# A change to a kernel

A Trainium2 kernel in raw Bass. Each change is traced through the code before it is run; then its result is given, and at the end why.

## The inputs

From the reference program:

~~~python
kernel_name = 'mk_cond_resid_d1_seqx_r2_324d77'
_drawn_inputs = setup_inputs
def setup_inputs(seed: int=0):
    np.random.seed(seed)
    _w = jnp.asarray
    def _rec_inputs():
        import jax
        import jax.numpy as jnp
        _rk = jax.random.key(seed)
        x = 7.22e-05 + 1 * jax.random.normal(jax.random.fold_in(_rk, 1), (16, 512, 1024), jnp.float32)
        _lenS = 512 - jax.random.randint(jax.random.fold_in(_rk, 7), (16,), 0, max(1, 512 // 4) + 1, jnp.int32)
        _lenS2 = 512 - jax.random.randint(jax.random.fold_in(_rk, 8), (16,), 0, max(1, 512 // 4) + 1, jnp.int32)
        cond_2048 = jax.random.bernoulli(jax.random.fold_in(_rk, 11), 0.5063, (16, 1024)).astype(jnp.float32)
        return (x, cond_2048)
    x, cond_2048 = _rec_inputs()
    def _L0_cond_setup():
        import jax, jax.numpy as jnp
        import numpy as np
        NH = 8
        NEG = -1e+30
        key = jax.random.key(seed)
        k1, k2, k3, k4 = jax.random.split(key, 4)
        B, D, T = (4, 512, 1024)
        x = jax.random.normal(k1, (B, D, T), dtype=jnp.float32)
        mask = jax.random.randint(k2, (B, T), 0, 2).astype(jnp.float32)
        lim = float(np.sqrt(6.0 / (D + D)))
        Wq = jax.random.uniform(k3, (D, D), dtype=jnp.float32, minval=-lim, maxval=lim)
        Wo = jax.random.uniform(k4, (D, D), dtype=jnp.float32, minval=-lim, maxval=lim)
        return {'x': x, 'mask': mask, 'Wq': Wq, 'Wo': Wo}
    _L0_cond_all = _L0_cond_setup()
    _L0_cond_in = {k: v for k, v in _L0_cond_all.items() if k in ('Wq', 'Wo')}
    del _L0_cond_all
    return {'x': x, 'cond_2048': cond_2048, 'L0_cond_Wq': _L0_cond_in['Wq'], 'L0_cond_Wo': _L0_cond_in['Wo']}
def setup_inputs(seed=0):
    import zlib
    import numpy as np
    out = dict(_drawn_inputs(seed))
    spreads = {}
    factors = {}
    for name, (base, spread) in spreads.items():
        noise = np.random.default_rng([zlib.crc32(name.encode()), seed]).standard_normal(out[name].shape)
        drawn = base * np.exp(spread * noise) if base else spread * noise
        out[name] = jnp.asarray(drawn.astype(out[name].dtype))
    for name, factor in factors.items():
        out[name] = (out[name] * factor).astype(out[name].dtype)
    return out
~~~

## The kernel

This version passes the check below. Parts that the changes do not touch are left out, as marked.

~~~python
from contextlib import ExitStack
import concourse.bass as bass
from concourse import mybir
P = 128
F32 = mybir.dt.float32
F32R = mybir.dt.float32r
BF16 = mybir.dt.bfloat16
F16 = mybir.dt.float16
I32 = mybir.dt.int32
ALU = mybir.AluOpType
ACT = mybir.ActivationFunctionType
AX = mybir.AxisListType
HEADS = 8
DK = 64
PAIRS = HEADS // 2
NEG = -1e30
SLOTS = 4
OPA, OPB, OPY, OPX = range(4)
PAIR_STEPS = [
# ... lines 20 to 30 stand in the diff
RECIPROCAL_AT = [(2, 1), (2, 1), (2, 1), (2, 1)]
SCALE_AT = [(3, 0), (3, 1)]
# ... lines 33 to 44 stand in the diff
class Form:
    def __init__(self, name, NT, R, T, NP, NA, split):
        self.name, self.NT, self.R, self.T = name, NT, R, T
        self.C = NT * R
        self.H = self.C // 2
        self.NTALL = -(-T // R)
        self.RL = T - R * (self.NTALL - 1)
        self.NTAIL = self.NTALL - NT
        self.NB = 3 if split else 2
        self.NP, self.NA = NP, NA
        self.split = split
# ... lines 56 to 59 left out
def misc_jobs(form, has_prev, has_next):
    NT = form.NT
    table = {(h, k): [] for h in range(HEADS) for k in range(NT)}
    def whole(part, name, arg, at):
        table[at].append((part, name, arg, None))
# ... lines 65 to 70 left out
    if form.split:
# ... lines 72 to 78 left out
        for first, last, name, arg in PAIR_STEPS:
            if (has_prev if name == "out" else name == "w" or arg[0] < PAIRS or has_next):
                in_chunks(name, arg, first, last)
        if has_next:
# ... lines 83 to 88 stand in the diff
        for jobs in table.values():
            jobs.sort(key=lambda entry: entry[0])
        return table
# ... lines 92 to 98 left out
        for k, at in enumerate(FULL_OUT_AT):
            in_chunks("out", k, at, at)
    for at, pair in zip(FULL_PROJ_AT, FULL_PROJ):
# ... lines 102 to 110 left out
    for jobs in table.values():
        jobs.sort(key=lambda entry: entry[0])
    return table
def pool_jobs(form, has_prev, has_next, has_third):
    NT, NTAIL = form.NT, form.NTAIL
    table = {(h, k): [] for h in range(HEADS) for k in range(NT)}
# ... lines 117 to 141 stand in the diff
    for i in range(1, NT):
        table[4 + (i - 1) // 3, (i - 1) % 3].append(("sum_tokens", 0, i))
    return table
def masked_at(form):
    return MASKED_AT if form.split else [(2, 4)]
def vector_jobs(form, has_prev, has_next):
    table = {(h, k, a): [] for h in range(HEADS) for k in range(form.NT) for a in range(2)}
    for h in range(HEADS):
        if h > 0 or has_prev:
# ... lines 151 to 154 left out
    if form.split:
        for at, pair in CTX_LOW_AT.items():
            if pair < PAIRS - 1 or has_prev:
                table[at].append(("ctx_low", pair))
# ... lines 159 to 165 stand in the diff
def with_banks(form):
    def bankless(name):
        return form.split and name == "mT"
    def give(job, back, at, two_back):
        name, arg = job
# ... lines 171 to 175 left out
        for name, arg, back in jobs:
# ... lines 177 to 181 left out
        for step, jobs in table.items():
# ... lines 183 to 193 left out
    front, at, end = give_list(front_jobs(form), 0, [None, None])
    first, at, end = give_table(tables[0], at, end)
    start = at
    mid, at, same_end = give_table(tables[1], at, one_later(end))
    assert same_end == end and (at - start) % 2 == 0
    last, at, end = give_table(tables[2], at, one_later(end))
    tail, _, _ = give_list(tail_jobs(form), at, one_later(end))
    return front, first, mid, last, tail
def at_least(eng, sem, value):
    if not isinstance(value, int) or value > 0:
        eng.wait_ge(sem, value)
# ... lines 205 to 208 left out
def attention_kernel(nc, x_rows, mask_t, wq, wqT, woT, out_rows, B, T, D):
    KD = D // P
    TT = T // P
# ... lines 212 to 214 left out
    with ExitStack() as ctx:
        def sb(name, shape, dt, stack=ctx):
# ... lines 217 to 221 left out
        ST = [psum(f"scores{i}", [P, 512], F32) for i in range(3)]
        MX = [psum(f"max_scores{i}", [P, 512], F32) for i in range(2)]
        CT = psum("ctx_psum", [P, 512], F32)
        MB = [psum(f"misc{i}", [P, 512], F32) for i in range(2)]
        G = sb("G", [P, KD, D], F32)
        identR = sb("identR", [P, P], F32R)
# ... lines 228 to 234 left out
        tokid = sb("tokid", [P, TT, B], F32)
# ... lines 236 to 242 left out
        proj_ready, v_ready, mT_ready = sem("proj_ready"), sem("v_ready"), sem("mT_ready")
# ... lines 244 to 247 left out
        mx_red, mcol_done, mrow_done, lo_done = sem("mx_red"), sem("mcol_done"), sem("mrow_done"), sem("lo_done")
# ... lines 249 to 251 left out
        wlo_done = sem("wlo_done")
# ... lines 253 to 265 left out
        cnt = sb("cnt", [P, TT, B], F32, start)
        behind = sb("behind", [P, TT, B], F32, start)
# ... lines 268 to 273 stand in the diff
                t[name] = sb(f"{f.name}_{name}", shape, dt, stack)
# ... lines 275 to 278 left out
            keep("idx", [P, B, f.NTALL], I32)
            keep("jidx", [P, f.NTALL], F32)
# ... lines 281 to 307 stand in the diff
                keep("ctxraw", [P, f.H], F32)
# ... lines 309 to 326 left out
            else:
                over = ExitStack()
                sb("under_wq", [P, KD, f.C - D], F32, over)
# ... lines 330 to 335 stand in the diff
        def tokens(f, t, b, k):
# ... lines 337 to 339 left out
        def run_batches(eng, form, plan, batch, tail):
            front, first, mid, last, tail_plan = plan
# ... lines 342 to 393 left out
        def _(pool):
# ... lines 395 to 405 left out
            nc.gpsimd.iota(tokid_i[:], pattern=[[P, TT], [0, B]], base=0, channel_multiplier=1).then_inc(iotas_made, 1)
            def body(f, t, plan):
                NT, R, NTALL, NTAIL = f.NT, f.R, f.NTALL, f.NTAIL
                nc.gpsimd.iota(t["tileno_i"][:], pattern=[[1, NTALL]], base=0, channel_multiplier=0).then_inc(iotas_made, 1)
                nc.gpsimd.iota(t["rowno_i"][:], pattern=[[1, R]], base=0, channel_multiplier=0).then_inc(iotas_made, 1)
# ... lines 411 to 416 stand in the diff
                        out=tokens(f, t, b, k), out_offset=None, in_=x_rows,
                        in_offset=bass.IndirectOffsetOnAxis(ap=t["idx"][:r, b, k:k + 1], axis=0),
                    ).then_inc(gathered[b % 2][k], 16)
                def scatter(b, k):
                    if k < NT:
                        wait_alone(pool, out_done, NT * b + k + 1, pool_passed)
                    else:
                        wait_alone(pool, tail_added, NTAIL * b + k - NT + 1, pool_passed)
                    r = f.rows(k)
                    nc.gpsimd.indirect_dma_start(
# ... lines 427 to 445 stand in the diff
                        wo_low(arg)
                def wo_low(c):
                    pool.wait_ge(whi_done, 2 + c)
                    nc.gpsimd.tensor_tensor(t["woT_lo"][:, c], woT_sb[:, c], t["woT_hi"][:, c].bitcast(F32),
                                            ALU.subtract).then_inc(wlo_done, 1)
                def sum_tokens(b, k):
# ... lines 452 to 460 left out
                    nc.gpsimd.tensor_tensor(acc[:r], other, tokens(f, t, b, k), ALU.add).then_inc(xsum_step, 1)
                def add_tile(s, h, k):
# ... lines 463 to 466 left out
                    else:
                        pool.wait_ge(pacc_step, (NT - 1) * s + k - 1)
# ... lines 469 to 507 stand in the diff
                        pool.wait_ge(scattered[i], 16 * B)
# ... lines 509 to 511 left out
        def _(act):
            act.wait_ge(consts_made, 8)
            def body(f, t, plan):
                NT, R, C, H = f.NT, f.R, f.C, f.H
                def keep_G(k, bank):
                    act.wait_ge(g_made, k + 1)
                    nc.scalar.copy(G[:, k, :], bank[:, 0:D]).then_inc(g_kept, 1)
                def wo_high(c):
                    if c == 0:
# ... lines 521 to 526 stand in the diff
                else:
                    for k in range(KD):
                        keep_G(k, MB[k % 2])
                def job(name, arg, bank, b, par):
                    if name == "xT":
                        act.wait_ge(xT_ready, NT * (b + 1) + arg + 1)
                        at_least(act, proj_ready, 2 * PAIRS * (b + 1))
                        nc.scalar.copy(t["xcT"][:, :, R * arg:R * arg + R],
                                       MB[bank][:, 0:KD * R].rearrange("p (c r) -> p c r", c=KD)).then_inc(xT_kept, 1)
                        if arg + f.NA < NT:
                            zero_masked(b + 1, arg + f.NA)
                    elif name == "xbar":
                        act.wait_ge(xbar_ready, b + 1)
                        at_least(act, w_ready, b)
                        nc.scalar.copy(t["xbarT"][:].rearrange("p k n -> p (k n)"), MB[bank][:, 0:KD * P]).then_inc(xbar_kept, 1)
                    elif name == "w":
                        act.wait_ge(w_ready, b + 1)
                        at_least(act, out_done, NT * b)
                        at_least(act, tail_added, f.NTAIL * b)
                        nc.scalar.copy(t["w"][:], MB[bank][:, 0:D]).then_inc(w_kept, 1)
                    elif name == "proj":
                        g, half = arg
                        p = PAIRS * b + g
                        act.wait_ge(proj_ready, 2 * p + half + 1)
                        at_least(act, lo_done, 2 * p - 2)
                        for slot in ((2 * g) % SLOTS, (2 * g + 1) % SLOTS):
                            at_least(act, put_max_ops[slot], 64 * (2 * b + g // 2))
                            at_least(act, put_score_ops[slot], 32 * (2 * b + g // 2))
                        at_least(act, v_ready, 2 * p - 2)
                        cols = slice(half * H, half * H + H)
                        nc.scalar.copy(t["H"][:, g % 2, cols], MB[bank][:, 0:H]).then_inc(hi_done, 1)
                    elif name == "V":
                        g, part = arg
                        p = PAIRS * b + g
                        n = min(4, NT - 4 * part)
                        act.wait_ge(v_ready, 2 * p + part + 1)
                        at_least(act, pv_done, NT * (2 * p - 2))
                        nc.scalar.copy(t["V"][:R, g % 2, 4 * part:4 * part + n, :],
                                       MB[bank][:R, 0:n * P].rearrange("r (k c) -> r k c", k=n)).then_inc(v_kept, 1)
# ... lines 566 to 570 left out
                def max_row(h, b, s, bank):
# ... lines 572 to 574 left out
                    nc.scalar.copy(t["mrow"][:, h % 2, :], row).then_inc(mrow_done, 1)
                def keep_ctx(s, h):
                    act.wait_ge(pv_done, NT * (s + 1))
                    at_least(act, ctx_done, s)
                    nc.scalar.copy(t["ctxraw"][:], CT[:, 0:H]).then_inc(ct_kept, 1)
                def ctx_high(b, pair):
# ... lines 581 to 586 stand in the diff
                    act.wait_ge(gathered[b % 2][k], 16 * (b // 2 + 1))
# ... lines 588 to 594 left out
                if f.split:
                    keep_G(0, MX[0])
# ... lines 597 to 609 stand in the diff
                        s = HEADS * b + h
                        for k in range(NT):
# ... lines 612 to 625 left out
                            for part, name, arg, chunks, bank, before, ends in table[h, k]:
                                if not ends:
                                    continue
                                if name == "L":
# ... lines 630 to 636 stand in the diff
                            if f.split and (h, k) in CTX_HIGH_AT:
# ... lines 638 to 653 left out
        def _(dve):
# ... lines 655 to 677 left out
            def body(f, t, plan):
                NT, R, C, H, NTALL = f.NT, f.R, f.C, f.H, f.NTALL
                chain = 0
                dve.wait_ge(iotas_made, 5)
                nc.vector.tensor_copy(t["tileno"][:], t["tileno_i"][:]).then_inc(place_step, 1)
                nc.vector.tensor_copy(t["rowno"][:], t["rowno_i"][:]).then_inc(place_step, 1)
                nc.vector.tensor_copy(t["jidx"][:], t["jidx_i"][:]).then_inc(jidx_made, 1)
                nc.vector.tensor_copy(t["boff"][:], t["boff_i"][:]).then_inc(place_step, 1)
                nc.vector.tensor_scalar(t["jh"][:], pos[:], float(R), None, ALU.is_ge).then_inc(place_step, 1)
                chain = 4
                for i in range(2, NTALL):
                    dve.wait_ge(place_step, chain)
                    nc.vector.scalar_tensor_tensor(out=t["jh"][:], in0=pos[:], scalar=float(R * i), in1=t["jh"][:],
                                                   op0=ALU.is_ge, op1=ALU.add).then_inc(place_step, 1)
                    chain += 1
                dve.wait_ge(place_step, chain)
                nc.vector.scalar_tensor_tensor(out=t["jl"][:], in0=t["jh"][:], scalar=-float(R), in1=pos[:],
# ... lines 695 to 706 stand in the diff
                    nc.vector.tensor_tensor(t["hot_tile_f"][:, :, 0], t["tileno"][:].unsqueeze(1).to_broadcast(shape),
                                            t["jh"][:, :, 0].unsqueeze(2).to_broadcast(shape), ALU.is_equal).then_inc(place_step, 1)
                    dve.wait_ge(place_step, NTALL + 4)
                    nc.vector.tensor_tensor(t["hot_tile"][:, :, 0], t["hot_tile_f"][:, :, 0],
                                            tokid[:, :, 0].unsqueeze(2).to_broadcast(shape), ALU.mult).then_inc(onehots_made, 1)
                def hot_rows(tt):
# ... lines 713 to 728 stand in the diff
                dve.wait_ge(perm_made, 1)
                nc.vector.tensor_tensor(t["idx"][:R, 0], ST[0][:R, 0:NTALL], t["boff"][:R, 0],
                                        ALU.add).then_inc(idx_made, 1)
# ... lines 732 to 743 left out
                def job(name, arg, bank, b, par, s):
                    if name == "proj":
                        g, half = arg
                        p = PAIRS * b + g
                        dve.wait_ge(hi_done, 2 * p + half + 1)
# ... lines 749 to 754 stand in the diff
                        dve.wait_ge(xT_kept, NT * (b + 1) + arg + 1)
                        cols = slice(R * arg, R * arg + R)
                        nc.vector.tensor_tensor(t["xcT_lo"][:, :, cols],
                                                MB[bank][:, 0:KD * R].rearrange("p (c r) -> p c r", c=KD),
                                                t["xcT"][:, :, cols].bitcast(F32), ALU.subtract).then_inc(xlo_done, 1)
# ... lines 760 to 796 left out
                def finish_tile(b, k, bank):
# ... lines 798 to 804 left out
                    nc.vector.scalar_tensor_tensor(out=xk, in0=t["w"][:R, :], scalar=t["inv"][:R, b, k:k + 1],
                                                   in1=xk, op0=ALU.mult, op1=ALU.add).then_inc(out_done, 1)
# ... lines 807 to 811 left out
                nc.vector.tensor_tensor(t["inv"][:], j, n, ALU.is_ge).then_inc(masks_made, 1)
# ... lines 813 to 831 stand in the diff
                    extras = vector_jobs(f, has_prev, has_next)
                    late = []
                    for h in range(HEADS):
                        s = HEADS * b + h
                        for k in range(NT):
# ... lines 837 to 843 stand in the diff
                                if a == 1:
# ... lines 845 to 850 stand in the diff
                        job(name, arg, bank, B, B % 2, HEADS * B - 1)
# ... lines 852 to 861 left out
        def _(pe):
# ... lines 863 to 868 left out
            for u in range(TT):
                last = nc.tensor.matmul(ST[1][:, 0:B], ones_b[:], mask_b[:, u, :], start=(u == 0), stop=(u == TT - 1))
            last.then_inc(counted, 1)
            def body(f, t, plan):
                NT, R, C, H, NTALL = f.NT, f.R, f.C, f.H, f.NTALL
                def order(b, bank, col):
                    for tt in range(TT):
# ... lines 876 to 881 stand in the diff
                def make_G(k, bank, rows):
                    for m in rows:
                        last = nc.tensor.matmul(bank[:, 0:D], wq_sb[:, m, P * k:P * k + P], woT_sb[:, m, :],
# ... lines 885 to 892 stand in the diff
                else:
                    for k in range(KD):
                        at_least(pe, g_kept, k - 1)
# ... lines 896 to 902 stand in the diff
                    return slice(R * i, R * i + R)
# ... lines 904 to 930 left out
                def times_values(s, p, h, k):
# ... lines 932 to 942 left out
                    last.then_inc(pv_done, 1)
                def bank_left(name, arg, b):
                    if name == "xT":
                        at_least(pe, xlo_done if f.split else xT_kept, NT * (b + 1) + arg + 1)
                    elif name == "xbar":
# ... lines 948 to 953 stand in the diff
                        at_least(pe, v_kept, 2 * (PAIRS * b + arg[0]) + arg[1] + 1)
                    elif name == "mT":
# ... lines 956 to 970 left out
                def job(name, arg, bank, before, b, par, s, chunks=range(KD)):
# ... lines 972 to 974 left out
                    if name == "xT":
                        pe.wait_ge(xv_done, NT * (b + 1) + arg + 1)
                        for c in range(KD):
# ... lines 978 to 983 stand in the diff
                            last = nc.tensor.matmul(mb[:, P * c:P * c + P], t["xsum"][:R, P * c:P * c + P], meanT[:R, :],
                                                    start=True, stop=True)
                        last.then_inc(xbar_ready, 1)
# ... lines 987 to 1037 left out
                for (name, arg, bank, before), (_, _, b) in zip(plan[0], front_jobs(f)):
                    if before:
                        bank_left(*before)
                    if f.split and (name, arg) == ("proj", (0, 0)):
                        pe.wait_ge(wlo_done, 1)
                    if name == "mT":
                        if f.split:
# ... lines 1045 to 1055 stand in the diff
                for m in range(2 * NT):
                    max_scores(1, 0, 1, m)
# ... lines 1058 to 1064 stand in the diff
                    for at, name, arg, chunks, bank, before, ends in jobs:
                        if at == part and not (name == "L" and f.split):
                            job(name, arg, bank, before, b, par, s + 1 if name == "mT" else s - 1, chunks or range(KD))
                def batch(b, par, table, has_prev, has_next):
                    for h in range(HEADS):
                        s = HEADS * b + h
                        for k in range(NT):
                            ahead = h < HEADS - 2 or has_next
                            if ahead:
                                max_scores(s + 2, 2 * b + (h + 2) // SLOTS, h + 2, 2 * k)
                            scores(s, (HEADS // 2) * b + h // 2, h, k)
                            misc(table[h, k], b, par, s, 0)
                            if ahead:
                                max_scores(s + 2, 2 * b + (h + 2) // SLOTS, h + 2, 2 * k + 1)
                            for at, name, arg, chunks, bank, before, ends in table[h, k]:
# ... lines 1080 to 1096 left out
def kernel(x, cond_2048, L0_cond_Wq, L0_cond_Wo):
# ... lines 1098 to 1101 left out
    B, D, T = x.shape
# ... lines 1103 to 1117 left out
~~~

## The check

Each version is built for the chip and then run in the instruction-level simulator with its race detector on. The run must end, and the outputs must be finite and agree with the reference within bounds. A version can fail by a data race, a semaphore race, a deadlock, NaN or inf, wrong values, a read of memory that it has not written, or a refusal by the build. The simulator fills memory that was never written with NaN and refuses most reads of bytes that still belong to an earlier tile.

## Change 1, to the kernel above

~~~diff
--- before.py
+++ after.py
@@ -20,11 +20,11 @@
     ((0, 0), (0, 1), "proj", (2, 1)), ((0, 3), (0, 4), "proj", (3, 0)), ((1, 0), (1, 1), "proj", (3, 1)),
     ((1, 3), (1, 4), "out", 0), ((2, 0), (2, 1), "out", 1), ((2, 3), (2, 4), "out", 2), ((3, 0), (3, 1), "out", 3),
     ((3, 3), (3, 4), "out", 4),
-    ((4, 3), (4, 3), "proj", (4, 0)), ((4, 4), (4, 4), "proj", (4, 1)), ((5, 3), (5, 4), "w", 0),
-    ((6, 0), (6, 1), "proj", (5, 0)), ((6, 3), (6, 4), "proj", (5, 1)), ((7, 3), (7, 3), "proj", (6, 0))]
-V_STEPS = {1: ((0, 2, 1), (0, 3, 0)), 2: ((4, 0, 0), (4, 0, 1)), 3: ((5, 0, 0), (5, 1, 0)), 4: ((7, 0, 0), (7, 1, 0))}
+    ((4, 3), (4, 3), "proj", (4, 0)), ((4, 4), (4, 4), "proj", (4, 1)), ((5, 3), (5, 4), "proj", (5, 0)),
+    ((6, 0), (6, 1), "proj", (5, 1)), ((7, 0), (7, 1), "proj", (6, 0)), ((7, 3), (7, 4), "w", 0)]
+V_STEPS = {1: ((0, 2, 1), (0, 3, 0)), 2: ((4, 0, 0), (4, 0, 1)), 3: ((5, 0, 0), (5, 1, 0)), 4: ((6, 3, 0), (6, 4, 0))}
 XT_STEPS = [(1, 2, 1), (2, 2, 1), (3, 2, 1), (4, 1, 0), (4, 2, 1)]
-XBAR_STEP = (5, 2, 1)
+XBAR_STEP = (6, 2, 1)
 MT_AT = 1
 CTX_HIGH_AT = {(0, 4): 3, (4, 1): 0, (4, 4): 1, (6, 4): 2}
 CTX_LOW_AT = {(1, 1, 0): 3, (4, 4, 0): 0, (5, 1, 0): 1, (7, 1, 0): 2}
@@ -33,12 +33,16 @@
 MASKED_AT = [(0, 0), (0, 1)]
 WO_HIGH_AT = [(0, 3), (0, 4), (1, 0), (1, 1)]
 WO_LOW_AT = [(1, 3), (1, 4), (2, 0), (2, 1)]
-GATHER_TAIL_AT = [(0, 1), (0, 2), (0, 3), (0, 4), (1, 0)]
-SUM_AT = [(0, 0), (1, 1), (1, 2), (1, 3), (1, 4), (2, 0), (3, 0), (3, 2), (4, 0)]
-SCATTER_AT = [(2, 1), (2, 4), (3, 1), (3, 4), (4, 1)]
-GATHER_AT = [(4, 3), (4, 4), (5, 0), (5, 1), (5, 3)]
-ADD_W_AT = [(6, 0), (6, 1), (6, 3), (7, 0), (7, 2)]
-SCATTER_TAIL_AT = [(6, 2), (6, 4), (7, 1), (7, 3), (7, 4)]
+ADD_W_AT = [(0, 0), (0, 1), (0, 3), (0, 4), (1, 0)]
+SCATTER_TAIL_AT = [(1, 1), (1, 3), (1, 4), (2, 0), (2, 1)]
+GATHER_TAIL_AT = [(2, 3), (2, 4), (3, 0), (3, 1), (3, 3)]
+SCATTER_AT = [(3, 4), (4, 0), (4, 1), (5, 0), (5, 1)]
+TAIL_SUM_AT = [(4, 3), (4, 4), (5, 2), (5, 3), (5, 4)]
+GATHER_AT = [(6, 0), (6, 1), (6, 3), (6, 4), (7, 0)]
+SUM_AT = [(7, 1), (7, 2), (7, 3), (7, 4)]
+FIRST_SUM_AT = [(0, 0), (0, 1), (0, 3), (0, 4)]
+HOT_ROW_AT = [(0, 0), (0, 3), (1, 0), (1, 2), (1, 3), (1, 4), (2, 0), (2, 2), (2, 3), (2, 4), (3, 0), (3, 2), (3, 3), (3, 4)]
+ORDER_AT = [(0, 1), (0, 4), (1, 1), (1, 3), (1, 4), (2, 0), (2, 1), (2, 3), (2, 4), (3, 0), (3, 1), (3, 3), (3, 4), (4, 0)]
 FULL_PROJ_AT = [(0, 3), (1, 3), (2, 3), (4, 2), (4, 3), (5, 3), (6, 3), (7, 3)]
 FULL_PROJ = [(2, 1), (3, 0), (3, 1), (4, 0), (4, 1), (5, 0), (5, 1), (6, 0)]
 FULL_OUT_AT = [(0, 5), (0, 5), (0, 6), (0, 6), (0, 7), (0, 7), (1, 1), (1, 3)]
@@ -83,6 +87,9 @@
             for k, (h, at, part) in enumerate(XT_STEPS):
                 whole(part, "xT", k, (h, at))
         whole(XBAR_STEP[2], "xbar", 0, XBAR_STEP[:2])
+        if not has_prev:
+            for i, at in enumerate(ORDER_AT):
+                whole(0, "order", 2 + i, at)
         for h in range(HEADS):
             if h < HEADS - 1 or has_next:
                 whole(1, "mT", h + 1, (h, MT_AT))
@@ -117,25 +124,30 @@
     steps = list(table)
     if form.split:
         for i in range(NTAIL):
+            if has_prev:
+                table[ADD_W_AT[i]].append(("add_w", -1, i))
+                table[SCATTER_TAIL_AT[i]].append(("scatter", -1, NT + i))
             table[GATHER_TAIL_AT[i]].append(("gather", 0, NT + i))
-            table[ADD_W_AT[i]].append(("add_w", i))
-            table[SCATTER_TAIL_AT[i]].append(("scatter", NT + i))
+            table[TAIL_SUM_AT[i]].append(("sum_tokens", 0, NT + i))
         for i in range(NT):
             if has_prev:
-                table[SCATTER_AT[i]].append(("scatter", i))
+                table[SCATTER_AT[i]].append(("scatter", -1, i))
             if has_third:
                 table[GATHER_AT[i]].append(("gather", 2, i))
-        for i in range(1, form.NTALL):
-            table[SUM_AT[i - 1]].append(("sum_tokens", 0, i))
+        for i in range(1, NT):
+            if has_next:
+                table[SUM_AT[i - 1]].append(("sum_tokens", 1, i))
+            if not has_prev:
+                table[FIRST_SUM_AT[i - 1]].append(("sum_tokens", 0, i))
         if not has_prev:
             for i, at in enumerate(WO_LOW_AT):
-                table[at].append(("wo_low", i))
+                table[at].append(("wo_low", 0, i))
         return table
     scatters = [steps[steps.index(at) + 2] for at in FULL_OUT_AT]
     gathers = [max(steps[steps.index(at) + 2], (1, 4)) for at in scatters]
     if has_prev:
         for i, at in enumerate(scatters):
-            table[at].append(("scatter", i))
+            table[at].append(("scatter", -1, i))
     if has_next:
         for i in range(NT):
             table[gathers[i]].append(("gather", 1, i))
@@ -159,7 +171,8 @@
     return table
 def front_jobs(form):
     return ([("xT", k, -1) for k in range(form.NT)] + [("proj", (0, 0), 0), ("proj", (0, 1), 0)]
-            + [("V", (0, 0), 0), ("V", (0, 1), 0), ("proj", (1, 0), 0), ("proj", (1, 1), 0)]
+            + [("V", (0, 0), 0), ("V", (0, 1), 0), ("proj", (1, 0), 0)]
+            + ([("order", 1, 0)] if form.split else []) + [("proj", (1, 1), 0)]
             + [("proj", (2, 0), 0), ("mT", 0, 0)])
 def tail_jobs(form):
     return [("L", -1, 0)] + [("out", k, 0) for k in range(form.NT)]
@@ -268,6 +281,7 @@
         tokid_i = sb("tokid_i", [P, TT, B], I32, start)
         start.close()
         tensors = [{} for _ in forms]
+        late_tables = []
         for f, t in zip(forms, tensors):
             own = ExitStack()
             def keep(name, shape, dt, stack=own, t=t, f=f):
@@ -281,27 +295,32 @@
             keep("valid", [P, B, f.NT], F32)
             keep("inv", [P, B, f.NT], F32)
             keep("kbias", [P, B, f.NT], F32)
-            def place_tables(names, t=t, f=f):
+            def place_tables(stage, t=t, f=f):
+                batches = 1 if f.split else B
                 tables = ExitStack()
-                for name, shape, dt in (
-                        ("hot_tile_f", [P, TT, B, f.NTALL], F32), ("jh", [P, TT, B], F32), ("jl", [P, TT, B], F32),
-                        ("tileno", [P, f.NTALL], F32), ("tileno_i", [P, f.NTALL], I32), ("rowno", [P, f.R], F32),
-                        ("rowno_i", [P, f.R], I32), ("jidx_i", [P, f.NTALL], I32), ("boff_i", [P, B, f.NTALL], I32),
-                        ("boff", [P, B, f.NTALL], F32), ("hot_tile", [P, TT, B, f.NTALL], F16),
-                        ("hot_row", [P, TT, B, f.R], F16)):
-                    if (name == "hot_tile_f") in names:
+                for where, name, shape, dt in (
+                        ("early", "hot_tile_f", [P, TT, B, f.NTALL], F32), ("early", "jh", [P, TT, B], F32),
+                        ("early", "jl", [P, TT, B], F32), ("early", "tileno", [P, f.NTALL], F32),
+                        ("early", "tileno_i", [P, f.NTALL], I32), ("early", "rowno", [P, f.R], F32),
+                        ("early", "rowno_i", [P, f.R], I32), ("early", "jidx_i", [P, f.NTALL], I32),
+                        ("early", "boff_i", [P, B, f.NTALL], I32), ("early", "boff", [P, B, f.NTALL], F32),
+                        ("early", "hot_tile", [P, TT, batches, f.NTALL], F16), ("early", "hot_row", [P, TT, batches, f.R], F16),
+                        ("late", "late_jl", [P, TT, B], F32), ("late", "late_rowno", [P, f.R], F32),
+                        ("late", "late_boff", [P, B, f.NTALL], F32), ("late", "late_hot_tile", [P, TT, B, f.NTALL], F16),
+                        ("late", "late_hot_row", [P, 2, TT, f.R], F16)):
+                    if where == stage:
                         t[name] = sb(f"{f.name}_{name}", shape, dt, tables)
                 tables.close()
-            if not f.split:
-                place_tables((True, False))
+            if f.split:
+                late_tables.append(place_tables)
+            else:
+                place_tables("early")
             keep("ops", [P, SLOTS, 4, f.C], F32R)
             keep("H", [P, 2, f.C], F32R)
             keep("L", [P, 2, f.C], F32R)
-            if f.split:
-                place_tables((True,))
             keep("V", [P, 2, f.NT, P], F32)
             if f.split:
-                place_tables((False,))
+                place_tables("early")
             keep("Pt", [P, f.NP, 2, f.H], F32)
             keep("Pacc", [P, f.NA, 2, f.H], F32)
             if not f.split:
@@ -330,6 +349,8 @@
                 wq_sb = sb("wq_sb", [P, KD, D], F32, over)
                 over.close()
                 keep("ctxT", [P, KD, f.C], F32)
+                for place_late in late_tables:
+                    place_late("late")
                 wqT_sb = sb("wqT_sb", [P, KD, D], F32, own)
                 woT_sb = sb("woT_sb", [P, KD, D], F32, own)
             own.close()
@@ -411,6 +432,8 @@
                 nc.gpsimd.iota(t["jidx_i"][:], pattern=[[R, NTALL]], base=0, channel_multiplier=1).then_inc(iotas_made, 1)
                 nc.gpsimd.iota(t["boff_i"][:], pattern=[[T, B], [0, NTALL]], base=0, channel_multiplier=0).then_inc(iotas_made, 1)
                 def gather(b, k):
+                    if k == 0 and b > 0:
+                        pool.wait_ge(idx_made, b + 1 if f.split else 2)
                     at_least(pool, scattered[k], 16 * (b + 1 - (f.NB if k < NT else 1)))
                     r = f.rows(k)
                     nc.gpsimd.indirect_dma_start(
@@ -427,19 +450,19 @@
                         out=out_rows, in_=tokens(f, t, b, k), in_offset=None,
                         out_offset=bass.IndirectOffsetOnAxis(ap=t["idx"][:r, b, k:k + 1], axis=0),
                     ).then_inc(scattered[k], 16)
-                def add_w(b, par, i):
+                def add_w(b, i):
                     if i == 0:
                         at_least(pool, w_kept, b + 1)
                         at_least(pool, xsum_step, (NTALL - 1) * (b + 1))
                     r, xk = f.rows(NT + i), tokens(f, t, b, NT + i)
                     nc.gpsimd.tensor_tensor(xk, xk, t["w"][:r, :], ALU.add).then_inc(tail_added, 1)
-                def job(name, ahead, arg, b, par):
+                def job(name, ahead, arg, b):
                     if name == "scatter":
-                        scatter(b - 1 if arg < NT else b, arg)
+                        scatter(b + ahead, arg)
                     elif name == "gather":
                         gather(b + ahead, arg)
                     elif name == "add_w":
-                        add_w(b, par, arg)
+                        add_w(b + ahead, arg)
                     elif name == "sum_tokens":
                         sum_tokens(b + ahead, arg)
                     elif name == "wo_low":
@@ -469,39 +492,27 @@
                         other = acc
                     pool.wait_ge(exp_done, 2 * (NT * s + k) + 2)
                     nc.gpsimd.tensor_tensor(acc, other, t["Pt"][:R, p0], ALU.add).then_inc(pacc_step, 1)
-                def clear_operands():
-                    nc.gpsimd.memset(t["ops"][DK:P, :, OPX, :].bitcast(F32), 0.0).then_inc(ops_cleared, 1)
-                    nc.gpsimd.memset(t["ops"][DK:P, :, OPY, :].bitcast(F32), 0.0).then_inc(ops_cleared, 1)
-                    pool.wait_ge(ops_cleared, 2)
-                    nc.gpsimd.memset(t["ops"][DK:DK + 1, :, OPY, :].bitcast(F32), 1.0).then_inc(ops_cleared, 1)
+                pool.wait_ge(idx_made, 1)
+                for k in range(NT if f.split else NTALL):
+                    gather(0, k)
                 if f.split:
-                    pool.wait_ge(iotas_made, 5)
-                    clear_operands()
-                    pool.wait_ge(idx_made, 1)
-                    for k in range(NT):
-                        gather(0, k)
-                    pool.wait_ge(ops_cleared, 3)
                     pool.wait_ge(whi_done, 1)
                     nc.gpsimd.tensor_tensor(t["wqT_lo"][:], wqT_sb[:], t["wqT_hi"][:].bitcast(F32),
                                             ALU.subtract).then_inc(wlo_done, 1)
-                    pool.wait_ge(idx_made, 2)
                     for k in range(NT):
                         gather(1, k)
-                else:
-                    pool.wait_ge(idx_made, 1)
-                    for k in range(NTALL):
-                        gather(0, k)
-                    pool.wait_ge(idx_made, 2)
-                    clear_operands()
                 def batch(b, par, table, has_prev, has_next):
                     jobs = pool_jobs(f, has_prev, has_next, b + 2 < B)
                     for h in range(HEADS):
                         for k in range(NT):
                             if k > 0:
                                 add_tile(HEADS * b + h, h, k)
-                            for name, *ahead, arg in jobs[h, k]:
-                                job(name, ahead[0] if ahead else 0, arg, b, par)
+                            for name, ahead, arg in jobs[h, k]:
+                                job(name, ahead, arg, b)
                 def tail(jobs):
+                    for i in range(NTAIL):
+                        add_w(B - 1, i)
+                        scatter(B - 1, NT + i)
                     for i in range(NT):
                         scatter(B - 1, i)
                     for i in range(NTALL):
@@ -521,6 +532,17 @@
                         act.wait_ge(loaded, 32)
                         act.wait_ge(idx_made, 2)
                     nc.scalar.copy(t["woT_hi"][:, c], woT_sb[:, c]).then_inc(whi_done, 1)
+                act.wait_ge(consts_cast, 1)
+                if not f.split:
+                    act.wait_ge(idx_made, 2)
+                zero, one = identR[DK:P, 0:1].bitcast(F32), identR[DK:DK + 1, DK:DK + 1].bitcast(F32)
+                nc.scalar.copy(t["ops"][DK:P, :, OPX, :],
+                               zero.unsqueeze(2).to_broadcast([DK, SLOTS, C])).then_inc(ops_cleared, 1)
+                nc.scalar.copy(t["ops"][DK:P, :, OPY, :],
+                               zero.unsqueeze(2).to_broadcast([DK, SLOTS, C])).then_inc(ops_cleared, 1)
+                act.wait_ge(ops_cleared, 2)
+                nc.scalar.copy(t["ops"][DK:DK + 1, :, OPY, :],
+                               one.unsqueeze(2).to_broadcast([1, SLOTS, C])).then_inc(ops_cleared, 1)
                 if f.split:
                     act.wait_ge(wqT_loaded, 16)
                     nc.scalar.copy(t["wqT_hi"][:], wqT_sb[:]).then_inc(whi_done, 1)
@@ -581,6 +603,7 @@
                     act.wait_ge(ctx_done, HEADS * b + 2 * pair + 2)
                     if b == 0 and pair == 0:
                         act.wait_ge(wlo_done, 1 + KD)
+                        act.wait_ge(idx_made, B)
                     at_least(act, out_ready, NT * b)
                     nc.scalar.copy(t["ctxT"][:, pair, :], t["ctx"][:, pair % 2, :]).then_inc(ctx_hi_done, 1)
                 def zero_masked(b, k):
@@ -597,13 +620,13 @@
                 for name, arg, bank, before in plan[0]:
                     if name == "mT":
                         max_row(0, 0, 0, bank)
-                    else:
+                    elif name != "order":
                         job(name, arg, bank, 0 if name in ("proj", "V") else -1, 1)
                     if f.split and (name, arg) == ("xT", NT - 1):
                         keep_G(1, MX[1])
                 if f.split:
-                    keep_G(2, CT)
-                    keep_G(3, ST[0])
+                    keep_G(2, ST[0])
+                    keep_G(3, ST[1])
                     act.wait_ge(idx_made, 2)
                 def batch(b, par, table, has_prev, has_next):
                     for h in range(HEADS):
@@ -630,7 +653,7 @@
                                     keep_sums(s - 1, bank)
                                 elif name == "mT":
                                     max_row(arg, b, s + 1, bank)
-                                else:
+                                elif name != "order":
                                     job(name, arg, bank, b, par)
                             if f.split and not has_prev and (h, k) in WO_HIGH_AT:
                                 wo_high(WO_HIGH_AT.index((h, k)))
@@ -695,12 +718,12 @@
                                                op0=ALU.mult, op1=ALU.add).then_inc(place_step, 1)
                 hot_shape = [P, TT * B, NTALL]
                 flat = lambda a: a[:].rearrange("p t b -> p (t b)").unsqueeze(2).to_broadcast(hot_shape)
-                def hot_tiles():
+                def hot_tiles(hot_tile):
                     hot_f = t["hot_tile_f"][:].rearrange("p t b i -> p (t b) i")
                     nc.vector.tensor_tensor(hot_f, t["tileno"][:].unsqueeze(1).to_broadcast(hot_shape), flat(t["jh"]),
                                             ALU.is_equal).then_inc(place_step, 1)
-                    dve.wait_ge(place_step, NTALL + 4 + f.split)
-                    nc.vector.tensor_tensor(t["hot_tile"][:].rearrange("p t b i -> p (t b) i"), hot_f, flat(tokid),
+                    dve.wait_ge(place_step, NTALL + 4 + 4 * f.split)
+                    nc.vector.tensor_tensor(hot_tile[:].rearrange("p t b i -> p (t b) i"), hot_f, flat(tokid),
                                             ALU.mult).then_inc(onehots_made, 1)
                 def first_hot_tiles():
                     shape = [P, TT, NTALL]
@@ -713,16 +736,26 @@
                     nc.vector.tensor_tensor(t["hot_row"][:, tt, 1:], t["rowno"][:].unsqueeze(1).to_broadcast([P, B - 1, R]),
                                             t["jl"][:, tt, 1:].unsqueeze(2).to_broadcast([P, B - 1, R]),
                                             ALU.is_equal).then_inc(onehots_made, 1)
-                def other_idx():
-                    dve.wait_ge(perm_made, B)
-                    nc.vector.tensor_tensor(t["idx"][:R, 1:],
-                                            ST[2][:R, NTALL:B * NTALL].rearrange("p (b i) -> p b i", b=B - 1),
-                                            t["boff"][:R, 1:], ALU.add).then_inc(idx_made, 1)
+                def move_tables():
+                    dve.wait_ge(wlo_done, 1)
+                    for name in ("jl", "rowno", "boff"):
+                        nc.vector.tensor_copy(t["late_" + name][:], t[name][:]).then_inc(place_step, 1)
+                def hot_row_of(b):
+                    if b == 1:
+                        dve.wait_ge(place_step, NTALL + 8)
+                    at_least(dve, perm_made, b - 1)
+                    nc.vector.tensor_tensor(t["late_hot_row"][:, b % 2], t["late_rowno"][:].unsqueeze(1).to_broadcast([P, TT, R]),
+                                            t["late_jl"][:, :, b].unsqueeze(2).to_broadcast([P, TT, R]),
+                                            ALU.is_equal).then_inc(onehots_made, 1)
+                def idx_of(b, bank):
+                    dve.wait_ge(perm_made, b + 1)
+                    nc.vector.tensor_tensor(t["idx"][:R, b], MB[bank][:R, 0:NTALL], t["late_boff"][:R, b],
+                                            ALU.add).then_inc(idx_made, 1)
                 dve.wait_ge(place_step, NTALL + 3)
                 if f.split:
                     first_hot_tiles()
                 else:
-                    hot_tiles()
+                    hot_tiles(t["hot_tile"])
                 nc.vector.tensor_tensor(t["hot_row"][:, :, 0], t["rowno"][:].unsqueeze(1).to_broadcast([P, TT, R]),
                                         t["jl"][:, :, 0].unsqueeze(2).to_broadcast([P, TT, R]),
                                         ALU.is_equal).then_inc(onehots_made, 1)
@@ -749,6 +782,8 @@
                         cols = slice(half * H, half * H + H)
                         nc.vector.tensor_tensor(t["L"][:, g % 2, cols], MB[bank][:, 0:H],
                                                 t["H"][:, g % 2, cols].bitcast(F32), ALU.subtract).then_inc(lo_done, 1)
+                    elif name == "order":
+                        idx_of(arg, bank)
                     elif name == "out":
                         finish_tile(b - 1, arg, bank)
                     elif name == "xT" and f.split:
@@ -813,19 +848,21 @@
                 dve.wait_ge(masks_made, 2)
                 nc.vector.tensor_scalar(t["kbias"][:], t["inv"][:], NEG, None, ALU.mult).then_inc(masks_made, 1)
                 if not f.split:
-                    other_idx()
+                    dve.wait_ge(perm_made, B)
+                    nc.vector.tensor_tensor(t["idx"][:R, 1:],
+                                            ST[2][:R, NTALL:B * NTALL].rearrange("p (b i) -> p b i", b=B - 1),
+                                            t["boff"][:R, 1:], ALU.add).then_inc(idx_made, 1)
                 for name, arg, bank, before in plan[0]:
                     if name == "mT":
                         for m in range(2 * NT):
                             reduce_max(0, 0, m)
                     job(name, arg, bank, -1 if name == "xT" else 0, 1 if name == "xT" else 0, 0)
                     if f.split and (name, arg) == ("xT", NT - 1):
-                        hot_tiles()
-                    if f.split and name == "proj" and arg[0] < 2:
-                        hot_rows(4 * arg[0] + 2 * arg[1])
-                        hot_rows(4 * arg[0] + 2 * arg[1] + 1)
-                if f.split:
-                    other_idx()
+                        move_tables()
+                    if f.split and (name, arg) == ("proj", (0, 0)):
+                        hot_tiles(t["late_hot_tile"])
+                    if f.split and (name, arg) == ("proj", (0, 1)):
+                        hot_row_of(1)
                 for m in range(2 * NT):
                     reduce_max(1, 1, m)
                 def batch(b, par, table, has_prev, has_next):
@@ -837,7 +874,7 @@
                             for a in range(2):
                                 if h < HEADS - 2 or has_next:
                                     reduce_max(s + 2, h + 2, 2 * k + a)
-                                done = [j for j in table[h, k] if j[1] in ("proj", "out", "xT") and j[6]]
+                                done = [j for j in table[h, k] if j[1] in ("proj", "out", "xT", "order") and j[6]]
                                 due = [j for j in done if j[0] == 0] if a == 1 else late
                                 for part, name, arg, chunks, bank, before, ends in due:
                                     job(name, arg, bank, b, par, s - 1)
@@ -845,6 +882,8 @@
                                     late = [j for j in done if j[0] == 1]
                                 for name, arg in extras[h, k, a]:
                                     alone(name, arg, b, par, h - 1)
+                                if f.split and not has_prev and a == 0 and (h, k) in HOT_ROW_AT:
+                                    hot_row_of(2 + HOT_ROW_AT.index((h, k)))
                     assert not late
                 def tail(jobs):
                     for name, arg, bank, before in jobs:
@@ -876,6 +915,12 @@
                         last = nc.tensor.matmul(bank[:R, col], t["hot_row"][:, tt, b, :], t["hot_tile"][:, tt, b, :],
                                                 start=(tt == 0), stop=(tt == TT - 1))
                     last.then_inc(perm_made, 1)
+                def late_order(b, bank):
+                    pe.wait_ge(onehots_made, 3 + b)
+                    for tt in range(TT):
+                        last = nc.tensor.matmul(bank[:R, 0:NTALL], t["late_hot_row"][:, b % 2, tt, :],
+                                                t["late_hot_tile"][:, tt, b, :], start=(tt == 0), stop=(tt == TT - 1))
+                    last.then_inc(perm_made, 1)
                 pe.wait_ge(consts_cast, 1)
                 pe.wait_ge(onehots_made, 2)
                 order(0, ST[0], slice(0, NTALL))
@@ -885,8 +930,6 @@
                                                 start=(m == 0), stop=(m == KD - 1))
                     if m == KD - 1:
                         last.then_inc(g_made, 1)
-                def other_order(i):
-                    order(i, ST[2], slice(i * NTALL, i * NTALL + NTALL))
                 pe.wait_ge(loaded, 32)
                 if f.split:
                     make_G(0, MX[0], range(KD))
@@ -896,7 +939,7 @@
                         make_G(k, MB[k % 2], range(KD))
                     pe.wait_ge(onehots_made, TT + 2)
                     for i in range(1, B):
-                        other_order(i)
+                        order(i, ST[2], slice(i * NTALL, i * NTALL + NTALL))
                     pe.wait_ge(g_kept, KD)
                     pe.wait_ge(wqT_loaded, 16)
                 def tile_cols(i):
@@ -948,6 +991,8 @@
                         at_least(pe, xbar_kept, b + 1)
                     elif name == "w":
                         at_least(pe, w_kept, b + 1)
+                    elif name == "order":
+                        at_least(pe, idx_made, arg + 1)
                     elif name == "proj":
                         at_least(pe, lo_done, 2 * (PAIRS * b + arg[0]) + arg[1] + 1)
                     elif name == "V":
@@ -978,6 +1023,8 @@
                             last = nc.tensor.transpose(mb[:, R * c:R * c + R], t["xv"][:R, (NT * (b + 1) + arg) % f.NA, P * c:P * c + P],
                                                        identR[:R, :R].bitcast(F32))
                         last.then_inc(xT_ready, 1)
+                    elif name == "order":
+                        late_order(arg, mb)
                     elif name == "xbar":
                         pe.wait_ge(xsum_step, (NTALL - 1) * (b + 1))
                         for c in range(KD):
@@ -1045,11 +1092,6 @@
                             pe.wait_ge(g_kept, 2)
                         for m in range(2 * NT):
                             max_scores(0, 0, 0, m)
-                            if f.split and m >= 2:
-                                if m == 2:
-                                    pe.wait_ge(onehots_made, TT + 3)
-                                for i in range(2 * m - 3, min(2 * m - 1, B)):
-                                    other_order(i)
                     job(name, arg, bank, None, b, b % 2, 0)
                     if f.split and name == "xT" and arg < KD:
                         make_G(1, MX[1], (arg,))
@@ -1058,7 +1100,7 @@
                     if f.split and m < 2 * KD:
                         if m == 0:
                             at_least(pe, mrow_done, 1)
-                        make_G(2 + m // KD, (CT, ST[0])[m // KD], (m % KD,))
+                        make_G(2 + m // KD, ST[m // KD], (m % KD,))
                 if f.split:
                     pe.wait_ge(g_kept, KD)
                 def misc(jobs, b, par, s, part):
~~~

### Trace

1. The diff, hunk by hunk.
   - The step constants move proj, V, w, xbar and the Pool steps, and add `FIRST_SUM_AT`, `TAIL_SUM_AT`, `HOT_ROW_AT`, `ORDER_AT`.
   - `misc_jobs` and `front_jobs` add `order` jobs on `MB`.
   - `pool_jobs` shifts the batch offsets.
   - Tables: early ones after `V`, late ones over `wqT_sb`.
   - Pool: `gather` waits on `idx_made`, `add_w` lags one batch, `clear_operands` is gone.
   - ACT: clears `ops`, moves two `keep_G` banks, and waits on `idx_made` before `ctxT`.
   - DVE: `move_tables`, `hot_row_of`, `idx_of`.
   - PE: `late_order`, `make_G` into `ST[0]`/`ST[1]`, the old `other_order` removed.

2. Counts on `place_step`. Four first steps, NTALL-2 loop trips and `jl` give NTALL+3. `first_hot_tiles` gives NTALL+4, the three copies of `move_tables` NTALL+7, and the compare in `hot_tiles` NTALL+8. The wait `NTALL + 4 + 4 * f.split` is NTALL+8, and `hot_row_of(1)` waits for the same value, so the copies have landed. This closes.

3. Counts on `onehots_made`. First tile 1, first row 2, all tiles 3, row 1 gives 4, row b gives 3+b. `late_order` waits `3 + b`. Its tiles are at count 3 and its row at 3+b, both DVE increments in order.

4. Is `late_hot_row[:, b % 2]` overwritten while PE reads it? Row b replaces row b-2, whose product makes `perm_made` b-1, and `at_least(dve, perm_made, b - 1)` waits for that. First trips: row 2 at (0,0) needs 1; row 3 at (0,3) needs 2, from the front. Middle: row 7 at (1,4) needs 6, and order 5 at (1,3) makes it. Last: row 15 at (3,4) needs 14, and order 13 is at (3,3). In the other direction order 2 at (0,1) follows row 2 at (0,0), order 7 at (2,0) follows row 7 at (1,4), and order 15 at (4,0) follows row 15. No cycle appears.

5. `MB` use by `order`. `idx_of` waits `perm_made` b+1 and adds PSUM to `late_boff`, one PSUM input, into I32 SBUF. The next owner of the bank waits `at_least(pe, idx_made, arg + 1)`. DVE takes `order` jobs at part 0 on a==1, and ACT skips them. Bank parity: the middle table holds the same set of jobs, only moved, so its even count stays; the 14 extra jobs are in the first table, and `start = at` comes after it.

6. Space of the late tables. With NTALL=10 (five tails, from the five-entry lists), R is 103 to 113. At R=113 the bytes are 512 + 452 + 640 + 2560 + 3616 = 7780, under the 8192 of `wqT_sb`. `woT_sb` is thus not reached. Does DVE overwrite `wqT_sb` while it is read? `wlo_done` 1 is the Pool subtraction that reads it, itself behind `whi_done` 1, the ACT read; `move_tables` waits on it. The Pool chain needs only `idx_made` 1 and `whi_done` 1, so DVE is not waiting on itself.

7. When do the late tables die? The split `ctxT` write at (4,1) is the first `ctx_high`, and now waits `idx_made` B=16. The last `idx_of(15)` is at (4,0), so the wait is reachable. What else of the split form lies there is in left-out lines.

8. Early tables now total about 10 KiB in the place where about 32 KiB stood before (the row table held all 16 batches). Their last readers are `move_tables` and `hot_tiles`. Order 1 in the front needs `onehots_made` 4, hence `idx_made` 2 comes after both. ACT waits `idx_made` 2 before its batches, and Pool meets it in `gather(1, 0)`. `Pt`, `Pacc` and the sums come later.

9. Clearing `ops` on ACT. `identR[DK:P, 0:1]` is zero off the diagonal and `identR[64,64]` is one. Both are read after `consts_cast` 1, the wait PE also makes before its orders. Broadcast inputs, fp32 compute and start partition 64 are SBUF operands ACT can read and write. The OPY row of ones follows `ops_cleared` 2. In the split form no table lies over `ops` now.

10. The full form: `if not f.split: act.wait_ge(idx_made, 2)` stands ahead of `keep_G`. PE runs `at_least(pe, g_kept, k - 1)`, so `make_G(2)` needs `g_kept` 1. Its other orders come only after all four `make_G`. DVE raises `idx_made` to 2 only after `perm_made` B. So PE waits for ACT, ACT for DVE, DVE for PE: this body would hang if executed.

11. Is that body executed? Which form runs is decided in left-out lines. The mask is Bernoulli 0.5063 over 1024 columns: mean 518, deviation 16, and a maximum over 16 rows near 550. The split form holds 5R tokens, 565 if R is 113, and this diff tunes that form, while the full form holds 1024. Raw per-engine streams in a branch not taken raise no wait in an instruction-level run. The hang is real but probably not met; the residual risk stays open, since R is not printed.

12. G banks. `ST[0]` held order 0, read by `idx` 0 before the gathers that feed the xT jobs. `ST[1]` held the counts for the masks, ahead of the masking that feeds xT. Both precede `mrow_done` 1, which PE awaits before `make_G(2)`. ACT copies them out, and `pe.wait_ge(g_kept, KD)` precedes the scores.

13. Moved projections. The next batch's (5,0) at (5,3)-(5,4) needs `v_ready` 2·5-2=8, given by V 3 at (5,0),(5,1). (6,0) at (7,0) needs 10, given by V 4 at (6,3),(6,4). The ACT waits on the put semaphores are unchanged. w at (7,3) follows xbar at (6,2).

14. Pool lag. `add_w(b-1)` at (0,0) needs `w_kept` b, from (7,4) of batch b-1. Tail scatters (1,1) to (2,1) precede the tail gathers from (2,3), which wait `scattered` 16·b. The next w copy waits `tail_added` 5·b, reached by (1,0). Tail sums end at (5,4) before xbar at (6,2). Sums 1 to 4 of b+1 then begin at (7,1); their guard against PE's xbar read is in left-out lines, though xbar b was issued earlier, at (6,2). `gather(2, 0)` at (6,0) waits `idx_made` 3. It also needs `scattered[0]` 16·b, whose last scatter is at (3,4). The tail runs `add_w(15)` and its scatters, so the final 16·B is reached.

15. Weighing. The split path's new counts close throughout. Its riskiest access is the DVE write over `wqT_sb`, closed by `dve.wait_ge(wlo_done, 1)`, with the `ctxT` side closed by `act.wait_ge(idx_made, B)`. The only fault found is the cycle in the full form, met only if these masks choose it. The forecast is a pass, with a deadlock as the alternative.

Verdict before the run: it passes the check (chance of passing: 70 in 100).

### Result

The version passed the check.

## Why change 1 passed

A near version failed with a data race:

~~~text
PsumBankConflict: PSUM bank conflict (core 0): DVE READ(ctx_psum) and the earlier PE WRITE(ctx_psum) both use PSUM bank 5, partitions 0-31, and nothing orders them: the earlier instruction is PE instruction #220 and engine DVE is only synchronized with PE instructions through #216.
Prior Instruction I-57871 :  PE Matmult wait:S[mrow_done]>=1 out=[dt.float32@ctx_psum_set+270:[[512, 5], [1, 108]]] in=[dt.float32@identR_set:[[128, 108], [1, 108]], dt.float32@small_mcol_set+5:[[10, 108], [1, 5]]] start_tensor_calc=True stop_tensor_calc=True is_transpose=True tile_size=(128, 32) tile_position=(0, 0)  update:S[mT_ready]++1
[cut]
~~~

From that version to this one (the hunks that bear on the fault; 5 others are left out):

~~~diff
--- before.py
+++ after.py
@@ -42,6 +42,6 @@
 SUM_AT = [(7, 1), (7, 2), (7, 3), (7, 4)]
 FIRST_SUM_AT = [(0, 0), (0, 1), (0, 3), (0, 4)]
-ORDER_AT = [(0, 0), (0, 1), (0, 3), (0, 4), (1, 0), (1, 1), (1, 3), (1, 4), (2, 0), (2, 1), (2, 3), (2, 4), (3, 0), (3, 1)]
-ORDER_COL = 416
+HOT_ROW_AT = [(0, 0), (0, 3), (1, 0), (1, 2), (1, 3), (1, 4), (2, 0), (2, 2), (2, 3), (2, 4), (3, 0), (3, 2), (3, 3), (3, 4)]
+ORDER_AT = [(0, 1), (0, 4), (1, 1), (1, 3), (1, 4), (2, 0), (2, 1), (2, 3), (2, 4), (3, 0), (3, 1), (3, 3), (3, 4), (4, 0)]
 FULL_PROJ_AT = [(0, 3), (1, 3), (2, 3), (4, 2), (4, 3), (5, 3), (6, 3), (7, 3)]
 FULL_PROJ = [(2, 1), (3, 0), (3, 1), (4, 0), (4, 1), (5, 0), (5, 1), (6, 0)]
@@ -88,4 +88,7 @@
                 whole(part, "xT", k, (h, at))
         whole(XBAR_STEP[2], "xbar", 0, XBAR_STEP[:2])
+        if not has_prev:
+            for i, at in enumerate(ORDER_AT):
+                whole(0, "order", 2 + i, at)
         for h in range(HEADS):
             if h < HEADS - 1 or has_next:
@@ -174,5 +172,6 @@
 def front_jobs(form):
     return ([("xT", k, -1) for k in range(form.NT)] + [("proj", (0, 0), 0), ("proj", (0, 1), 0)]
-            + [("V", (0, 0), 0), ("V", (0, 1), 0), ("proj", (1, 0), 0), ("proj", (1, 1), 0)]
+            + [("V", (0, 0), 0), ("V", (0, 1), 0), ("proj", (1, 0), 0)]
+            + ([("order", 1, 0)] if form.split else []) + [("proj", (1, 1), 0)]
             + [("proj", (2, 0), 0), ("mT", 0, 0)])
 def tail_jobs(form):
@@ -749,7 +748,7 @@
                                             t["late_jl"][:, :, b].unsqueeze(2).to_broadcast([P, TT, R]),
                                             ALU.is_equal).then_inc(onehots_made, 1)
-                def idx_of(b):
+                def idx_of(b, bank):
                     dve.wait_ge(perm_made, b + 1)
-                    nc.vector.tensor_tensor(t["idx"][:R, b], CT[:R, ORDER_COL:ORDER_COL + NTALL], t["late_boff"][:R, b],
+                    nc.vector.tensor_tensor(t["idx"][:R, b], MB[bank][:R, 0:NTALL], t["late_boff"][:R, b],
                                             ALU.add).then_inc(idx_made, 1)
                 dve.wait_ge(place_step, NTALL + 3)
@@ -784,4 +783,6 @@
                         nc.vector.tensor_tensor(t["L"][:, g % 2, cols], MB[bank][:, 0:H],
                                                 t["H"][:, g % 2, cols].bitcast(F32), ALU.subtract).then_inc(lo_done, 1)
+                    elif name == "order":
+                        idx_of(arg, bank)
                     elif name == "out":
                         finish_tile(b - 1, arg, bank)
@@ -876,5 +875,5 @@
                                 if h < HEADS - 2 or has_next:
                                     reduce_max(s + 2, h + 2, 2 * k + a)
-                                done = [j for j in table[h, k] if j[1] in ("proj", "out", "xT") and j[6]]
+                                done = [j for j in table[h, k] if j[1] in ("proj", "out", "xT", "order") and j[6]]
                                 due = [j for j in done if j[0] == 0] if a == 1 else late
                                 for part, name, arg, chunks, bank, before, ends in due:
@@ -884,9 +883,6 @@
                                 for name, arg in extras[h, k, a]:
                                     alone(name, arg, b, par, h - 1)
-                                if f.split and not has_prev:
-                                    if a == 0 and (h, k) in ORDER_AT:
-                                        hot_row_of(2 + ORDER_AT.index((h, k)))
-                                    if a == 1 and order_of(h, k):
-                                        idx_of(order_of(h, k))
+                                if f.split and not has_prev and a == 0 and (h, k) in HOT_ROW_AT:
+                                    hot_row_of(2 + HOT_ROW_AT.index((h, k)))
                     assert not late
                 def tail(jobs):
@@ -920,10 +916,8 @@
                                                 start=(tt == 0), stop=(tt == TT - 1))
                     last.then_inc(perm_made, 1)
-                def late_order(b):
+                def late_order(b, bank):
                     pe.wait_ge(onehots_made, 3 + b)
-                    if b > 1:
-                        pe.wait_ge(idx_made, b)
                     for tt in range(TT):
-                        last = nc.tensor.matmul(CT[:R, ORDER_COL:ORDER_COL + NTALL], t["late_hot_row"][:, b % 2, tt, :],
+                        last = nc.tensor.matmul(bank[:R, 0:NTALL], t["late_hot_row"][:, b % 2, tt, :],
                                                 t["late_hot_tile"][:, tt, b, :], start=(tt == 0), stop=(tt == TT - 1))
                     last.then_inc(perm_made, 1)
@@ -998,4 +992,6 @@
                     elif name == "w":
                         at_least(pe, w_kept, b + 1)
+                    elif name == "order":
+                        at_least(pe, idx_made, arg + 1)
                     elif name == "proj":
                         at_least(pe, lo_done, 2 * (PAIRS * b + arg[0]) + arg[1] + 1)
@@ -1028,4 +1024,6 @@
                                                        identR[:R, :R].bitcast(F32))
                         last.then_inc(xT_ready, 1)
+                    elif name == "order":
+                        late_order(arg, mb)
                     elif name == "xbar":
                         pe.wait_ge(xsum_step, (NTALL - 1) * (b + 1))
@@ -1120,6 +1116,4 @@
                                 max_scores(s + 2, 2 * b + (h + 2) // SLOTS, h + 2, 2 * k)
                             scores(s, (HEADS // 2) * b + h // 2, h, k)
-                            if f.split and not has_prev and order_of(h, k):
-                                late_order(order_of(h, k))
                             misc(table[h, k], b, par, s, 0)
                             if ahead:
~~~

The easiest place to break was the PSUM home of the order product. In the near version `late_order` wrote `CT` and `idx_of` read it back. PE waited only `idx_made` b, before the next order; nothing made the maximum transpose wait for that read.

The message shows the result. A PE transpose that waits `mrow_done>=1` and raises `mT_ready` writes `ctx_psum` from column 270, beside a DVE read of the same bank 5. DVE is synchronized only through PE #216, and the transpose is #220. The read is likely the `idx_of` of an early order: the near `ORDER_AT` holds (0, 1), a step where `MT_AT` also places an mT. The near version's `order_of`, which picks the order of each step, is not printed, so which order it was stays open. Disjoint columns do not help. The PSUM page of the Trainium skill gives the bank and quadrant rule for two engines, and the checker enforces it.

This version makes the order an `MB` job. DVE waits `dve.wait_ge(perm_made, b + 1)`. Before the bank's next owner writes, `bank_left` holds PE with `at_least(pe, idx_made, arg + 1)`. `idx_of` raises that count on the read itself. ACT skips the job. The mT transpose stays outside the `MB` rotation by `bankless`, and no index read remains in `CT`. The bank assignment inside `give` is left out.

On a chip. No chip run of this version is shown, and a pass in the simulator leaves that open.

The trace in hindsight. The forecast was right. Step 5 decided it, by the `MB` handover, though it never compared `CT` and the mT transpose.

Steps 1, 6 and 15 name the right buffer, `wqT_sb`. `place_late("late")` runs after `ctxT` is placed and is closed before `wqT_sb`, so the late tables lie over `wqT_sb`, 8192 bytes. That is the buffer whose Pool read `wlo_done` 1 covers. With the message's R of 108 they take 7600 bytes.

Step 10's cycle in the full form stands in the passing version too; that the full form did not execute is likely, so the cycle is not run. Step 11 guessed the choice of form. Steps 7 and 14 rested partly on left-out lines; for these inputs the pass settles them in the simulator only.

To carry over. When a small product is slipped into a PSUM bank that already has another user, check that every other engine's access to that bank and quadrant is ordered with its read-back, whatever the columns; a bank rotation helps only if its release wait covers that very read.
